# Layer-1 tile counting: pair one-hots split by partition half, key layout and scratch views to match, count copies shared between ScalarE and VectorE

A Trainium2 kernel in raw Bass, reviewed for correctness before it was run.

## The reference

~~~python
import numpy as np
import jax
import jax.numpy as jnp
def _softmax(x, axis=-1):
    return jax.nn.softmax(x, axis=axis)
def _gelu(x):
    return jax.nn.gelu(x, approximate=True)
def _silu(x):
    return jax.nn.silu(x)
def _sigmoid(x):
    return jax.nn.sigmoid(x)
def _layernorm(x, axis=-1, eps=1e-05):
    m = jnp.mean(x, axis=axis, keepdims=True)
    v = jnp.var(x, axis=axis, keepdims=True)
    return (x - m) / jnp.sqrt(v + eps)
def _scatter_add(tgt, idx, src, axis=0):
    return tgt.at[idx].add(src)
def _segment_sum(src, seg, n):
    return jax.ops.segment_sum(src, seg, n)
kernel_name = 'mk_gnn_preln_d2_gnn_r8_390278'
def setup_inputs(seed: int=0):
    np.random.seed(seed)
    _w = jnp.asarray
    def _rec_inputs():
        import jax
        import jax.numpy as jnp
        _gk = jax.random.key(seed)
        x = -8.776e-05 + 1 * jax.random.normal(jax.random.fold_in(_gk, 1), (12500, 64), jnp.float32)
        src = jax.random.randint(jax.random.fold_in(_gk, 2), (400000,), 0, 12500, jnp.int32)
        dst = jax.random.randint(jax.random.fold_in(_gk, 3), (400000,), 0, 12500, jnp.int32)
        _o = jnp.argsort(dst, stable=True)
        src = src[_o]
        dst = dst[_o]
        edge_attr_32 = 0.000167468 + 1.0002 * jax.random.normal(jax.random.fold_in(_gk, 11), (400000, 32), jnp.float32)
        return (x, src, dst, edge_attr_32)
    x, src, dst, edge_attr_32 = _rec_inputs()
    def _L0_gnn_setup():
        import jax, jax.numpy as jnp
        import numpy as np
        EPS = 1e-05
        def _layernorm(x, g, b):
            mu = jnp.mean(x, axis=-1, keepdims=True)
            var = jnp.mean((x - mu) ** 2, axis=-1, keepdims=True)
            return (x - mu) * jax.lax.rsqrt(var + EPS) * g + b
        N, E, IN, ED, OUT = (10000, 160000, 64, 32, 64)
        key = jax.random.key(seed)
        ks = jax.random.split(key, 12)
        def lin(k, fan_in, shape):
            bound = 1.0 / np.sqrt(fan_in)
            return jax.random.uniform(k, shape, jnp.float32, -bound, bound)
        return {'node_features': jax.random.normal(ks[0], (N, IN), jnp.float32), 'edge_index': jax.random.randint(ks[1], (2, E), 0, N, jnp.int64), 'edge_features': jax.random.normal(ks[2], (E, ED), jnp.float32), 'W1': lin(ks[3], IN + ED, (IN + ED, OUT)), 'b1': lin(ks[4], IN + ED, (OUT,)), 'g1': jnp.ones((OUT,), jnp.float32), 'be1': jnp.zeros((OUT,), jnp.float32), 'W2': lin(ks[5], OUT, (OUT, OUT)), 'b2': lin(ks[6], OUT, (OUT,)), 'Wu': lin(ks[7], OUT + IN, (OUT + IN, OUT)), 'bu': lin(ks[8], OUT + IN, (OUT,)), 'gn': jnp.ones((OUT,), jnp.float32), 'bn': jnp.zeros((OUT,), jnp.float32)}
    _L0_gnn_all = _L0_gnn_setup()
    _L0_gnn_in = {k: v for k, v in _L0_gnn_all.items() if k in ('W1', 'b1', 'g1', 'be1', 'W2', 'b2', 'Wu', 'bu', 'gn', 'bn')}
    del _L0_gnn_all
    def _L1_gnn_setup():
        import jax, jax.numpy as jnp
        import numpy as np
        EPS = 0.0
        key = jax.random.key(seed)
        ks = jax.random.split(key, 5)
        N, E, D_IN, D_H, D_OUT = (6250, 100000, 64, 256, 64)
        x = jax.random.normal(ks[0], (N, D_IN), dtype=jnp.float32)
        edge_index = jax.random.randint(ks[1], (2, E), 0, N, dtype=jnp.int64)
        W1 = jax.random.normal(ks[2], (D_IN, D_H), dtype=jnp.float32) * (1.0 / np.sqrt(D_IN))
        b1 = jnp.zeros((D_H,), dtype=jnp.float32)
        W2 = jax.random.normal(ks[3], (D_H, D_OUT), dtype=jnp.float32) * (1.0 / np.sqrt(D_H))
        b2 = jnp.zeros((D_OUT,), dtype=jnp.float32)
        return {'x': x, 'edge_index': edge_index, 'W1': W1, 'b1': b1, 'W2': W2, 'b2': b2}
    _L1_gnn_all = _L1_gnn_setup()
    _L1_gnn_in = {k: v for k, v in _L1_gnn_all.items() if k in ('W1', 'b1', 'W2', 'b2')}
    del _L1_gnn_all
    return {'x': x, 'src': src, 'dst': dst, 'edge_attr_32': edge_attr_32, 'L0_gnn_W1': _L0_gnn_in['W1'], 'L0_gnn_b1': _L0_gnn_in['b1'], 'L0_gnn_g1': _L0_gnn_in['g1'], 'L0_gnn_be1': _L0_gnn_in['be1'], 'L0_gnn_W2': _L0_gnn_in['W2'], 'L0_gnn_b2': _L0_gnn_in['b2'], 'L0_gnn_Wu': _L0_gnn_in['Wu'], 'L0_gnn_bu': _L0_gnn_in['bu'], 'L0_gnn_gn': _L0_gnn_in['gn'], 'L0_gnn_bn': _L0_gnn_in['bn'], 'L1_gnn_W1': _L1_gnn_in['W1'], 'L1_gnn_b1': _L1_gnn_in['b1'], 'L1_gnn_W2': _L1_gnn_in['W2'], 'L1_gnn_b2': _L1_gnn_in['b2']}
def reference(x, src, dst, edge_attr_32, L0_gnn_W1, L0_gnn_b1, L0_gnn_g1, L0_gnn_be1, L0_gnn_W2, L0_gnn_b2, L0_gnn_Wu, L0_gnn_bu, L0_gnn_gn, L0_gnn_bn, L1_gnn_W1, L1_gnn_b1, L1_gnn_W2, L1_gnn_b2):
    import jax
    import jax.numpy as jnp
    def _L0_gnn_ref(node_features, edge_index, edge_features, W1, b1, g1, be1, W2, b2, Wu, bu, gn, bn):
        import jax, jax.numpy as jnp
        import numpy as np
        EPS = 1e-05
        def _layernorm(x, g, b):
            mu = jnp.mean(x, axis=-1, keepdims=True)
            var = jnp.mean((x - mu) ** 2, axis=-1, keepdims=True)
            return (x - mu) * jax.lax.rsqrt(var + EPS) * g + b
        src_idx, tgt_idx = (edge_index[0], edge_index[1])
        N = node_features.shape[0]
        src_feats = node_features[src_idx]
        h = jnp.concatenate([src_feats, edge_features], axis=-1)
        h = jax.nn.silu(_layernorm(h @ W1 + b1, g1, be1))
        messages = jax.nn.silu(h @ W2 + b2)
        agg = jax.ops.segment_sum(messages, tgt_idx, num_segments=N)
        combined = jnp.concatenate([agg, node_features], axis=-1)
        updated = jax.nn.silu(combined @ Wu + bu)
        return _layernorm(updated, gn, bn)
    def _L1_gnn_ref(x, edge_index, W1, b1, W2, b2):
        import jax, jax.numpy as jnp
        import numpy as np
        EPS = 0.0
        src, dst = (edge_index[0], edge_index[1])
        msgs = x[src]
        agg = jax.ops.segment_sum(msgs, dst, num_segments=x.shape[0])
        h = (1.0 + EPS) * x + agg
        h = jnp.maximum(h @ W1 + b1, 0.0)
        return h @ W2 + b2
    edge_index = jnp.stack([src, dst])
    h = jnp.maximum(_layernorm(x, axis=-1), 0.0)
    x = x + _L0_gnn_ref(h, edge_index, edge_attr_32, L0_gnn_W1, L0_gnn_b1, L0_gnn_g1, L0_gnn_be1, L0_gnn_W2, L0_gnn_b2, L0_gnn_Wu, L0_gnn_bu, L0_gnn_gn, L0_gnn_bn)
    h = jnp.maximum(_layernorm(x, axis=-1), 0.0)
    x = x + _L1_gnn_ref(h, edge_index, L1_gnn_W1, L1_gnn_b1, L1_gnn_W2, L1_gnn_b2)
    return x
_drawn_inputs = setup_inputs
def setup_inputs(seed=0):
    import zlib
    import numpy as np
    out = dict(_drawn_inputs(seed))
    spreads = {'L0_gnn_g1': (1.0, 0.2),
     'L0_gnn_be1': (0.0, 0.1),
     'L0_gnn_gn': (1.0, 0.2),
     'L0_gnn_bn': (0.0, 0.1),
     'L1_gnn_b1': (0.0, 0.8),
     'L1_gnn_b2': (0.0, 0.8)}
    factors = {'L0_gnn_bu': 2.668}
    for name, (base, spread) in spreads.items():
        noise = np.random.default_rng([zlib.crc32(name.encode()), seed]).standard_normal(out[name].shape)
        drawn = base * np.exp(spread * noise) if base else spread * noise
        out[name] = jnp.asarray(drawn.astype(out[name].dtype))
    for name, factor in factors.items():
        out[name] = (out[name] * factor).astype(out[name].dtype)
    return out
~~~

## The kernel before

This version passed the check below.

Parts that the change does not touch are left out, as marked.

~~~python
import concourse.bass as bass
from concourse import mybir
from contextlib import ExitStack
def build_gnn(nc, x, src, dst, src_rows, dst_rows, dst_heads, head_cols, edge_quads, W1, b1, g1, be1, W2, b2, Wu, bu, gn, bn, M1, c1, M2, c2, out):
    f32, bf16, i32, i16 = mybir.dt.float32, mybir.dt.bfloat16, mybir.dt.int32, mybir.dt.int16
    ALU = mybir.AluOpType
    ACT = mybir.ActivationFunctionType
    X = mybir.AxisListType.X
    EPS = 1e-5
    N, F = x.shape
    ED = W1.shape[0] - F
    BLOCKS, BC = src.shape[1], src.shape[2]
    EB = 128 * BC
    UN = 4
    ROUNDS = -(-BLOCKS // UN)
    WIN = 40
    WINDOWS = -(-N // WIN)
    H = M1.shape[1]
    HS = H // 128
    TP = max(t for t in range(1, 129) if N % t == 0)
    T = N // TP
    Q = 4
    CH = 20 if T % 20 == 0 else Q
    CHUNKS = T // CH
    BQ = CH // Q
    PAIRS = BC // 2
    QUADS = BC // 4
    COLS = dst_rows.shape[1] - 1
    E = COLS * 128
    SLOTS = 64
    NT = -(-N // 128)
    TILES = 72
    T0 = NT - TILES
    ITER = TILES // 2
    GN = 3
    HEAD = 8
    HQ = 20
    KC = COLS // 125
    KP = COLS // CHUNKS
    GP = 8
    GPS = 64 // GP
    GW = 128
# ... lines 43 to 46 left out
    with ctx:
        def sb(name, shape, dt=f32):
            return ctx.enter_context(nc.sbuf_tensor(name, shape, dt))
# ... lines 50 to 69 left out
        def sem(name):
            return ctx.enter_context(nc.semaphore(name))
        ptab = nc.dram_tensor("layer0_rows", (N, F), f32, kind="Internal").ap()
        htab = nc.dram_tensor("layer1_rows", (N, F), f32, kind="Internal").ap()
        xtab = nc.dram_tensor("residual_rows", (N, F), f32, kind="Internal").ap()
        ktab = nc.dram_tensor("source_keys", (E + SLOTS,), f32, kind="Internal").ap()
# ... lines 76 to 115 left out
        XB = T * F * 4
        UPD = XB + 5 * CH * F * 4 + 2 * Q * TP * 4
        SETUP = UPD + Q * F * 4
        CNT = 2 * GW * T * 2
# ... lines 120 to 130 left out
        upd = view([TP, CH, F])
        rest = view([TP, CH, F])
        again(XB)
        iot = view([128, 128], i32)
        wint = view([128, WIN], i32)
        iol_i = view([128, 256], i32)
        ioh_i = view([128, 4 * T], i32)
        again(XB)
        zn = view([128, UN, BC, F])
        sq = view([128, UN, BC, F])
        msgT = view([128, 2, PAIRS * 128])
        again(XB)
        HB = 3
        hid = view([128, HB, HS, Q * TP])
        again()
        cnt = view([128, 2, GW * T], bf16)
        raw = view([128, 3 * F])
        ohl = view([128, 2, GP // 2, 128, 2], bf16)
        ohk = view([128, 2, GP // 2, 2 * T, 2], bf16)
        keyl = view([128, TILES, 64], bf16)
        keyh = view([128, TILES, 64], bf16)
        again(UPD)
        slot_test = [view([128, 16, SLOTS], bf16) for _ in range(2)]
        buq = view([1, Q, F])
        again(SETUP)
        dst_n1 = view([128, COLS + 1], i32)
        relc = view([128, COLS], bf16)
        part_i = view([128, KP], i32)
        part_f = view([128, KP])
        part_k = view([128, KP, 2], bf16)
        tri = view([128, 128])
        onesm = view([128, 128])
        again(SETUP)
        eq23 = [view([128, COLS], bf16) for _ in range(2)]
        again(SETUP)
        hol = view([125, 2, HQ // 2, 128, 2], bf16)
        hoh = view([125, 2, HQ // 2, NT, 2], bf16)
# ... lines 168 to 187 left out
        ps = ctx.enter_context(nc.psum_tensor("ps", [128, 8, 512], f32))
# ... lines 189 to 198 left out
        NORM = 15
        def wait(eng, semaphore, value):
            if not isinstance(value, int) or value > 0:
                eng.wait_ge(semaphore, value)
        def repeated(eng, count, body, lead=1):
            for g in range(lead):
                body(g)
            with eng.Fori(lead, count) as g:
                body(g)
        turns = {}
        def wait_alone(eng, name):
            if name not in turns:
                turns[name] = sem(f"turns_of_{name}")
            eng.sem_inc(turns[name], 1)
        HALF = 6
        RSTD = 12
# ... lines 215 to 270 left out
        WL = 16 * 23
        KEYS = 7
        eqs = [gat[:, :, :, :].rearrange("p j c f -> p (j c f)").bitcast(bf16)[:, 0:COLS],
               one_hots[:, :].bitcast(bf16)[:, 0:COLS]] + eq23
        with nc.Block() as block:
            @block.sync
            def _(sp):
# ... lines 278 to 280 left out
                sp.dma_start(w1n[F:2 * F, :], W1[0:F, :]).then_inc(s_w, 16)
                sp.dma_start(b1r[:, :], b1.unsqueeze(0)).then_inc(s_w, 16)
                sp.wait_ge(s_const, 2)
                for k in range(2):
# ... lines 285 to 290 left out
                for h in range(HS):
                    sp.dma_start(c1col[:, h:h + 1], c1[h * 128:(h + 1) * 128].unsqueeze(1)).then_inc(s_w, 16)
                for k in range(2):
                    sp.dma_start(gcol[k * F:(k + 1) * F, 0:1], g1.unsqueeze(1)).then_inc(s_w, 16)
                    sp.dma_start(gcol[k * F:(k + 1) * F, 1:2], be1.unsqueeze(1)).then_inc(s_w, 16)
                    sp.dma_start(b2col[k * F:(k + 1) * F, :], b2.unsqueeze(1)).then_inc(s_w, 16)
                for k, row in enumerate((bu, gn, bn, c2), 1):
                    sp.dma_start(rows[:, k, :], row.unsqueeze(0)).then_inc(s_w, 16)
                sp.dma_start(dst_n1[:, :], dst_rows).then_inc(s_dn, 16)
                sp.dma_start(dst_all[:, :, :], dst).then_inc(s_dst, 16)
# ... lines 301 to 305 left out
                sp.wait_ge(s_key, 1)
                sp.dma_start(ktab[E:E + SLOTS].unsqueeze(0), part_f[0:1, 0:SLOTS]).then_inc(s_pz, 16)
                def load_part(g):
                    wait(sp, s_key, 1 + KEYS * g)
# ... lines 310 to 369 left out
            def _(v):
# ... lines 371 to 377 left out
                v.wait_ge(s_iota, 6)
                v.tensor_scalar(ident[:, :], iot[:, :], 0.0, None, ALU.is_equal).then_inc(s_const, 1)
                v.tensor_scalar(identb[:, :], iot[:, :], 0.0, None, ALU.is_equal).then_inc(s_const, 1)
                v.tensor_scalar(tri[:, :], iot[:, :], 0.0, None, ALU.is_gt).then_inc(s_const, 1)
                v.tensor_copy(winf[:, :], wint[:, :]).then_inc(s_const, 1)
                v.tensor_copy(iol[:, :, :].rearrange("p k e -> p (k e)"), iol_i[:, :]).then_inc(s_const, 1)
                v.tensor_copy(ioh[:, :, :].rearrange("p k e -> p (k e)"), ioh_i[:, :]).then_inc(s_const, 1)
                v.tensor_scalar(shift[:, :], number_i[:, :], 64.0, float(T + 1), ALU.is_ge, ALU.mult).then_inc(s_const, 1)
                def chunk(g):
                    v.wait_ge(s_x[g], 16)
# ... lines 388 to 412 left out
                def compare(w):
                    wait(v, s_cnt, w - 3)
                    v.tensor_scalar(eqs[w % 4], relc[:, :], float(w), None, ALU.is_equal).then_inc(s_eq, 1)
                def ordered():
                    v.wait_ge(s_dn, 16)
# ... lines 418 to 437 left out
                def column_keys():
# ... lines 439 to 441 left out
                    for w in range(HEAD):
                        v.tensor_scalar(node[:, w, :], head_k[:, :], float(w), None, ALU.add).then_inc(s_hk, 1)
                    v.wait_ge(s_hk, 1 + HEAD)
                    v.tensor_scalar(node_hi[:, :, :], node[:, :, :], 1.0 / 128, -63.5 / 128, ALU.mult, ALU.add).then_inc(s_hk, 1)
                    v.wait_ge(s_hk, 2 + HEAD)
                    v.tensor_scalar(node_hi[:, :, :], node_hi[:, :, :], float(3 << 22), float(3 << 22),
                                    ALU.add, ALU.subtract).then_inc(s_hk, 1)
                    v.wait_ge(s_hk, 3 + HEAD)
                    v.scalar_tensor_tensor(key_lo[:, :].rearrange("p (w k) -> p w k", w=HEAD), node_hi[:, :, :], -128.0,
                                           node[:, :, :], ALU.mult, ALU.add).then_inc(s_hk, 1)
                    v.tensor_copy(key_hi[:, :], node_hi[:, :, :].rearrange("p w k -> p (w k)")).then_inc(s_hk, 1)
                    v.wait_ge(s_hk, 5 + HEAD)
                def spread(keys, i, n):
                    return keys[:, i * HQ:(i + 1) * HQ].rearrange("p (a b) -> p a b", b=2).unsqueeze(2)\
                        .broadcast_to([125, HQ // 2, n, 2])
                def column_one_hots(i):
                    s = i % 2
                    wait(v, s_hist, i - 1)
                    v.tensor_tensor(hol[:, s, :, :, :], iol[0:125, :, :].unsqueeze(1).broadcast_to([125, HQ // 2, 128, 2]),
                                    spread(key_lo, i, 128), ALU.is_equal).then_inc(s_hoh, 1)
                    v.tensor_tensor(hoh[:, s, :, :, :],
                                    iol[0:125, 0:NT, :].unsqueeze(1).broadcast_to([125, HQ // 2, NT, 2]),
                                    spread(key_hi, i, NT), ALU.is_equal).then_inc(s_hoh, 1)
                    v.wait_ge(s_hoh, 3 * i + 2)
                    v.tensor_tensor(hoh[:, s, :, :, :], hoh[:, s, :, :, :], spread(key_cnt, i, NT), ALU.mult).then_inc(s_hoh, 1)
                chunk(0)
                weights()
# ... lines 469 to 508 left out
            def _(a):
# ... lines 510 to 516 left out
                def columns(g, q):
                    wait(a, s_tr, BQ * g + q + 1)
                    wait(a, s_cT, BQ * g + max(q - 1, 0))
                    wait(a, s_pr, BQ * g + max(q - 1, 0))
                    a.activation(cols[:, q % 2, :], tp[q % 2][:, 0:Q * TP], ACT.Copy).then_inc(s_cp, 1)
                def table_rows(g, q):
                    wait(a, s_pr, BQ * g + q + 1)
                    wait(a, s_ps[q], 16 * g)
                    a.activation(prow[:, q * Q:(q + 1) * Q, :],
                                 mp[q % 2][0:TP, 0:Q * F].rearrange("p (t f) -> p t f", t=Q),
                                 ACT.Copy).then_inc(s_prc, 1)
                def step(g):
                    last = g - 1
# ... lines 530 to 540 left out
                    if g == 1:
                        a.wait_ge(s_srcl, 16)
                        a.activation(src_all[:, :, :], src_raw[:, :, :], ACT.Copy).then_inc(s_src, 1)
                a.wait_ge(s_const, 14)
                for g in range(CHUNKS + 1):
                    step(g)
            @block.tensor
            def _(pe):
# ... lines 549 to 551 left out
                def turn(g, q):
                    wait(pe, s_cp, BQ * g + max(q - 1, 0))
                    for t in range(Q):
                        mm = pe.transpose(tp[q % 2][:, t * TP:(t + 1) * TP], hpad[:, q * Q + t, :],
                                          ident[0:TP, 0:TP])
                    mm.then_inc(s_tr, 1)
                def column_counts(w):
                    pe.wait_ge(s_eq, w + 1)
                    for k in range(KC):
                        mm = pe.matmul(zp[1][0:125, w * KC + k:w * KC + k + 1], eqs[w % 4][:, k * 125:(k + 1) * 125],
                                       one_col[:, :], start=True, stop=True)
                    mm.then_inc(s_cnt, 1)
                def column_products(i):
                    last = HEAD * KC // HQ - 1
                    pe.wait_ge(s_hoh, 3 * i + 3)
                    for q in range(HQ):
                        mm = pe.matmul(zp[0][:, 0:NT], hol[:, i % 2, q // 2, :, q % 2], hoh[:, i % 2, q // 2, :, q % 2],
                                       start=(i == 0 and q == 0), stop=(i == last and q == HQ - 1))
                    mm.then_inc(s_hist, 1)
                beside = {(0, 1 + w): (column_counts, w) for w in range(4)}
                beside.update({(1, 1 + w - 4): (column_counts, w) for w in range(4, HEAD)})
# ... lines 573 to 575 left out
                def chunk(g):
                    wait(pe, s_pad, g + 1)
                    turn(g, 0)
                    for q in range(BQ):
# ... lines 580 to 585 left out
                        for t in range(Q):
                            mm = pe.matmul(mp[q % 2][0:TP, t * F:(t + 1) * F], cols[F:2 * F, q % 2, t * TP:(t + 1) * TP],
                                           w1n[F:2 * F, :], start=False, stop=(t == Q - 1))
                        mm.then_inc(s_pr, 1)
                        if (g, q) in beside:
                            what, i = beside[g, q]
# ... lines 592 to 641 left out
        def block_of(t, n):
            return t[:, n, :] if isinstance(n, int) else t[:, bass.ds(n, 1), :].rearrange("p o c -> p (o c)")
        def load_edges(sp, n, j, done):
            of = edge_quads[n, :, :] if isinstance(n, int) else edge_quads[bass.ds(n, 1), :, :].rearrange("o k e -> (o k) e")
            sp.dma_start(ea[:, j, :, :].rearrange("k q e -> k (q e)"), of).then_inc(done, 16)
        def indices(a, n, half, j):
            return a.activation(idx[:, half, j, :], block_of(src_all, n), ACT.Copy)
# ... lines 649 to 655 left out
        def window_of(v, n):
            b = v.value_load(base_int[0:1, bass.ds(n, 1)], min_val=0, max_val=N)
            return cT[0:F, bass.ds(b, WIN)]
        def add_even(v, to, of):
            return v.tensor_tensor(to, to, of[0:F, 0:WIN], ALU.add)
        def add_odd(v, to, of):
            return v.tensor_tensor(to, to, of[F:2 * F, WIN:2 * WIN], ALU.add)
        def before(j):
            return 1 if j == 0 else 2
        DB = 2 * UN
# ... lines 666 to 671 left out
        def rounds(step, lag):
# ... lines 673 to 676 left out
            for j in range(BLOCKS - whole * DB + lag):
                step(whole, j)
        def flagged(eng):
            return eng.value_load(flag[0:1, 0:1], min_val=0, max_val=1)
        g_idx = sem("l0_index_ready")
# ... lines 682 to 699 left out
        NORMED, TURN, HID, SECOND, FEAT, BACK, MSG, HOT, WSUM, WADD = 6, 8, 9, 10, 11, 12, 13, 12, 14, 15
        EARLY = 1
        AHEAD = 4
# ... lines 703 to 706 left out
        with nc.Block() as block:
# ... lines 708 to 764 left out
            def _(a):
                def squares(e, j):
                    half, q = whole_round(e, j, 1)
                    if in_rounds(q):
                        wait(a, g_z, min(q * UN + UN, BLOCKS) if isinstance(q, int) else q * UN + UN)
                        wait(a, g_red, q)
                        a.activation(sq[:, :, :, :].rearrange("p j c f -> p (j c f)"),
# ... lines 772 to 774 left out
                def step(e, j):
# ... lines 776 to 778 left out
                    if there(n):
                        wait(a, g_t, n + 1)
                        wait(a, g_m, n + 1 - UN)
                        a.activation(hT[:, s, :], tp[(j - HID) % 2][:, 0:PAIRS * 128], ACT.Silu,
                                     bias=gcol[:, 1:2], scale=gcol[:, 0:1]).then_inc(g_h, 1)
                    s, n = lagged(e, j, MSG)
                    if there(n):
# ... lines 786 to 798 left out
            def _(v):
# ... lines 800 to 806 left out
                def chain(e, j, k):
                    _, q = whole_round(e, j, 1)
                    if in_rounds(q):
                        wait(v, g_ra if k else g_red, q * RSTD + k if k else q + 1)
                        rstd_step(v, k, st[:, 0, :], st[:, 1, :], st[:, 2, :]).then_inc(g_ra, 1)
                def z_ready(e, j):
# ... lines 813 to 820 left out
                def sums_added(e, j):
                    s, n = lagged(e, j, WADD)
                    if there(n):
# ... lines 824 to 826 left out
                        to = window_of(v, n)
                        add_even(v, to, of).then_inc(g_even, 1)
                        wait(v, g_even, n + 1)
                        add_odd(v, to, of).then_inc(g_add, 1)
                def normalised(e, j):
                    s, n = lagged(e, j, NORMED)
# ... lines 833 to 869 left out
        def general(layer, table):
# ... lines 871 to 890 left out
            def scalar(a):
                with a.Fori(0, BLOCKS) as n:
                    a.wait_ge(x_done, n + 1)
                    indices(a, n, 0, 0).then_inc(x_idx, 1)
                    if layer == 0:
# ... lines 896 to 898 left out
                        a.activation(hT[:, 0, :], tp[0][:, 0:PAIRS * 128], ACT.Silu,
                                     bias=gcol[:, 1:2], scale=gcol[:, 0:1]).then_inc(x_h, 1)
                        a.wait_ge(x_m, n + 1)
                        messages_by_feature(a, 0).then_inc(x_mt, 1)
                        a.wait_ge(x_bt, n + 1)
                        messages(a, 0).then_inc(x_msg, 1)
            def tensor(pe):
                with pe.Fori(0, BLOCKS) as n:
# ... lines 907 to 920 left out
                    with pe.Fori(0, WINDOWS) as w:
                        k = n * WINDOWS + w
                        pe.wait_ge(x_oh, k + 1)
                        pe.wait_ge(x_add, k + 1)
                        window_sums(pe, 0, msg[:, 0, :, :] if layer == 0 else gat[:, 0, :, :], ag[0]).then_inc(x_sum, 1)
            def vector(v):
                v.sem_inc(x_done, 1)
# ... lines 928 to 1005 left out
        CB = 16
        batches_of_tiles = [range(c * CB, min((c + 1) * CB, TILES)) for c in range(CHUNKS)]
        assert CHUNKS * CB >= TILES
        GB = ITER * GN
# ... lines 1010 to 1012 left out
        far = [t[:, 1024:1024 + GB // 2 * BC] for t in rooms]
        def held(c):
            return rooms[c % 2].bitcast(bf16)[:, 0:CB * 2 * SLOTS].rearrange("p (t k e) -> p t k e", t=CB, e=2)
        with nc.Block() as block:
# ... lines 1017 to 1039 left out
            def _(pe):
                def update(g):
                    for q in range(BQ):
# ... lines 1043 to 1046 left out
                        for t in range(Q):
                            at = (g * CH + q * Q + t) * TP
                            mm = pe.matmul(mp[q % 2][0:TP, t * F:(t + 1) * F], cT[:, at:at + TP], wu[:, :],
                                           start=False, stop=(t == Q - 1))
                        mm.then_inc(u_u, 1)
                def turn_rows(g):
                    wait(pe, u_h, g + 1)
                    for q in range(BQ):
                        wait(pe, u_cp, BQ * g + max(q - 1, 0))
                        for t in range(Q):
                            mm = pe.transpose(tp[q % 2][0:F, t * TP:(t + 1) * TP], prow[:, q * Q + t, :],
                                              ident[0:TP, 0:TP])
                        mm.then_inc(u_t, 1)
                def turn_keys(c):
                    pe.wait_ge(u_key, c + 1)
                    wait(pe, u_kl, 2 * c)
                    wait(pe, u_kh, 2 * c)
                    for k in range(len(batches_of_tiles[c])):
                        for e, to in ((0, zp), (1, ag)):
                            for h in range(2):
                                mm = pe.matmul(to[k // 8][h * 64:(h + 1) * 64, k % 8 * 64:(k % 8 + 1) * 64],
                                               held(c)[:, k, :, e], identb[:, h:128:2], start=True, stop=True)
                    mm.then_inc(u_kt, 1)
                update(0)
                for g in range(CHUNKS):
                    if g + 1 < CHUNKS:
                        update(g + 1)
                    if g > 0:
                        turn_keys(g - 1)
                    turn_rows(g)
                turn_keys(CHUNKS - 1)
            @block.scalar
            def _(a):
                def silu(g, batches):
                    for q in batches:
                        wait(a, u_u, BQ * g + q + 1)
                        wait(a, u_c, 2 * g - 1)
                        a.activation(upd[:, q * Q:(q + 1) * Q, :],
                                     mp[q % 2][0:TP, 0:Q * F].rearrange("p (t f) -> p t f", t=Q),
                                     ACT.Silu).then_inc(u_s, 1)
# ... lines 1087 to 1089 left out
                def high_part(g):
# ... lines 1091 to 1095 left out
                    wait(a, u_h, g + 1)
                    a.activation(parts_of(g)[:, :, 0, :], prow[:, :, :], ACT.Copy).then_inc(u_hi, 1)
                def copy_rows(g):
                    for q in range(BQ):
                        wait(a, u_t, BQ * g + q + 1)
                        a.activation(cT[0:F, g * (CH * TP) + q * Q * TP:g * (CH * TP) + (q + 1) * Q * TP],
                                     tp[q % 2][0:F, 0:Q * TP], ACT.Copy).then_inc(u_cp, 1)
                def middle_part(g):
                    wait(a, u_left, g + 1)
                    a.activation(parts_of(g)[:, :, 1, :], rest[:, :, :], ACT.Copy).then_inc(u_mid, 1)
                def copy_keys(c):
                    wait(a, u_kt, c + 1)
                    n = len(batches_of_tiles[c])
                    for to, of, done in ((keyl, zp, u_kl), (keyh, ag, u_kh)):
                        for i in range(2):
                            lo, hi = 8 * i, min(8 * i + 8, n)
                            if hi > lo:
                                a.activation(to[:, c * CB + lo:c * CB + hi, :],
                                             of[i][:, 0:(hi - lo) * 64].rearrange("p (t j) -> p t j", j=64), ACT.Identity,
                                             bias=shift[:, :] if done is u_kh else 0.0).then_inc(done, 1)
                silu(0, range(BQ))
                square(0, 0)
                for g in range(CHUNKS):
                    if g + 1 < CHUNKS:
                        silu(g + 1, range(2))
                    square(g, 1)
                    if g + 1 < CHUNKS:
                        silu(g + 1, range(2, BQ))
                    if g > 0:
                        middle_part(g - 1)
                    high_part(g)
                    if g + 1 < CHUNKS:
                        square(g + 1, 0)
                    if g > 0:
                        copy_keys(g - 1)
                    copy_rows(g)
                copy_keys(CHUNKS - 1)
                middle_part(CHUNKS - 1)
            @block.vector
            def _(v):
                def mean_of(of, base):
                    v.tensor_reduce(stat[:, 0, :], of, X, ALU.add).then_inc(u_v, 1)
                    v.wait_ge(u_v, base + 1)
                    v.tensor_scalar(stat[:, 1, :], stat[:, 0, :], 1.0 / F, None, ALU.mult).then_inc(u_v, 1)
# ... lines 1140 to 1201 left out
                    wait(sp, u_x, 3 * g + 3)
                    sp.dma_start(xtab_t[:, g * CH:(g + 1) * CH, :], xs[:, g * CH:(g + 1) * CH, :]).then_inc(u_xst, 16)
                    wait(sp, u_h, g + 1)
                    sp.dma_start(htab_t[:, g * CH:(g + 1) * CH, :], prow[:, :, :]).then_inc(u_st, 16)
                for g in range(CHUNKS):
                    chunk(g)
                sp.wait_ge(u_st, 16 * CHUNKS)
                sp.wait_ge(u_xst, 16 * CHUNKS)
        k_idx = sem("l1_index_ready")
        L0_ROWS = ROUNDS * 16 * BC
        k_oh = sem("l1_one_hot_ready")
        k_sum = sem("l1_window_summed")
        k_even = sem("l1_even_sums_added")
        k_add = sem("l1_sums_added")
        d_low = sem("low_one_hots_ready")
        d_key = sem("pair_one_hots_ready")
        d_use = sem("pairs_multiplied")
        d_copy = sem("counts_copied")
        d_sum = sem("tile_summed")
        d_raw = sem("tile_sums_copied")
        d_turn = sem("tile_sums_turned")
        d_add = sem("tile_sums_added")
        built = [ps[:, 2 * k:2 * k + 2, 0:4 * T] for k in range(2)]
        wide = ps[:, 4, 0:3 * F]
        turned = ps[0:F, 5, 0:GW]
        agl = [ps[:, 6 + k, :] for k in range(2)]
        CHS = 16
        FIRST_PART = 2
        SUMS = ({8: 0}, {3: 1, 13: 2})
        NEXT = ({10: 0}, {5: 1, 15: 2})
        HOTS = ({6: 1}, {4: 2, 7: 3})
        ADDS = ({1: -1, 6: 0}, {3: 1})
        TURN_AT, ADD_AT = 4, 5
        SUMMED = (8, CHS + 3, CHS + 13)
        def two(body):
            def both(e):
                body(2 * e, 0, e)
                body(2 * e + 1, 1, e)
            return both
        def tiles(eng, body):
            repeated(eng, ITER - 1, two(body))
            two(body)(ITER - 1)
        def tile_of(t, d):
            return t[:, d, :] if isinstance(d, int) else t[:, bass.ds(d, 1), :].rearrange("p o c -> p (o c)")
        def first(d, n):
            return isinstance(d, int) and d < n
        with nc.Block() as block:
            @block.gpsimd
            def _(pool):
                def step(r, j):
                    n = r * GN + j
                    wait(pool, k_idx, n + 1)
                    wait(pool, k_sum, n - GN + 1)
                    wait_alone(pool, "gpsimd")
                    for c in range(BC):
                        wait(pool, d_use, (r - 1) * (2 * CHS) + SUMMED[j] + 2 + 4 * c // 3)
                        wait_alone(pool, "gpsimd")
                        gather_column(pool, htab, 0, j, c, g_gat[j])
                def both(r):
                    for j in range(GN):
                        step(r, j)
                with pool.If(flagged(pool) == 0):
                    repeated(pool, ITER, both)
            @block.scalar
            def _(a):
                def index(r, j):
                    n = r * GN + j
                    wait(a, k_sum, n - GN + 1)
                    indices(a, n, 0, j).then_inc(k_idx, 1)
                def raw_sums(d):
                    wait(a, d_sum, d + 1)
                    wait(a, d_turn, d)
                    a.activation(raw[:, :], wide, ACT.Copy).then_inc(d_raw, 1)
                def tile(d, s, e):
                    for ch in range(CHS):
                        wait(a, d_use, d * CHS + ch + 1)
                        if ch == 0:
                            wait(a, d_sum, d - 1)
                        a.activation(cnt[0:TP, s, ch * 8 * T:(ch + 1) * 8 * T].rearrange("p (b k) -> p b k", b=2),
                                     built[ch % 2][0:TP, :, :], ACT.Copy).then_inc(d_copy, 1)
                        if ch == 0 and not first(d, 2):
                            raw_sums(d - 2)
                        if ch in NEXT[s] and not (isinstance(e, int) and e == ITER - 1):
                            index(e + 1, NEXT[s][ch])
                with a.If(flagged(a) == 0):
                    for j in range(GN):
                        index(0, j)
                    tiles(a, tile)
                    raw_sums(TILES - 2)
                    raw_sums(TILES - 1)
            @block.tensor
            def _(pe):
                def sums(r, j):
                    n = r * GN + j
                    wait(pe, g_gat[j], r * (16 * BC) + L0_ROWS + 16 * BC)
                    wait(pe, k_oh, n + 1)
                    wait(pe, k_add, n + 1 - before(j))
                    window_sums(pe, j, gat[:, j, :, :], agl[j % 2]).then_inc(k_sum, 1)
                def product(d, s, lo, hi):
                    if lo == 0:
                        wait(pe, d_copy, (d + 1) * CHS)
                        wait(pe, d_raw, d)
                    for t in range(lo, hi):
                        mm = pe.matmul(wide, cnt[0:TP, s, t:t + (GW - 1) * T + 1:T],
                                       hparts[:, t, :, :].rearrange("p k f -> p (k f)"), start=(t == 0), stop=(t == T - 1))
                    if hi == T:
                        mm.then_inc(d_sum, 1)
                def turn(d):
                    wait(pe, d_raw, d + 1)
                    wait(pe, d_add, d)
                    for k in range(3):
                        mm = pe.matmul(turned, raw[:, k * F:(k + 1) * F], ident[:, :], start=(k == 0), stop=(k == 2))
                    mm.then_inc(d_turn, 1)
                def pairs(d, ch):
                    wait(pe, d_copy, d * CHS + ch - 1)
                    if ch % 2 == 0:
                        wait(pe, d_key, d * GPS + ch // 2 + 1)
                    for i in range(4):
                        k = (ch % 2) * 4 + i
                        mm = pe.matmul(built[ch % 2][:, i // 2, (i % 2) * 2 * T:(i % 2 + 1) * 2 * T],
                                       ohl[:, ch // 2 % 2, k // 2, :, k % 2], ohk[:, ch // 2 % 2, k // 2, :, k % 2],
                                       start=True, stop=True)
                    mm.then_inc(d_use, 1)
                def tile(d, s, e):
                    for ch in range(CHS):
                        pairs(d, ch)
                        if ch == TURN_AT and not first(d, 2):
                            turn(d - 2)
                        if ch in SUMS[s]:
                            sums(e, SUMS[s][ch])
                        if ch >= FIRST_PART and not first(d, 1):
                            parts = CHS - FIRST_PART
                            product(d - 1, 1 - s, (ch - FIRST_PART) * T // parts, (ch - FIRST_PART + 1) * T // parts)
                with pe.If(flagged(pe) == 0):
                    tiles(pe, tile)
                    turn(TILES - 2)
                    product(TILES - 1, 1, 0, T)
                    turn(TILES - 1)
            @block.vector
            def _(v):
# ... lines 1342 to 1350 left out
                    to = window_of(v, n)
                    add_even(v, to, agl[j % 2]).then_inc(k_even, 1)
                    v.wait_ge(k_even, n + 1)
                    add_odd(v, to, agl[j % 2]).then_inc(k_add, 1)
                def add_tile(d, blocks):
                    wait(v, d_turn, d + 1)
                    wait(v, k_add, blocks)
                    wait(v, d_add, d)
                    at = (T0 + d) * 128
                    to = cT[0:F, at:at + GW] if isinstance(d, int) else cT[0:F, bass.ds(at, GW)]
                    v.tensor_tensor(to, to, turned, ALU.add).then_inc(d_add, 1)
                def spread(keys, d, g, n):
                    return tile_of(keys, d)[:, g * GP:(g + 1) * GP].rearrange("p (a b) -> p a b", b=2).unsqueeze(2)\
                        .broadcast_to([128, GP // 2, n, 2])
                def one_hot_pairs(d, g):
                    wait(v, d_use, (d * GPS + g - 1) * 2)
                    v.tensor_tensor(ohl[:, g % 2, :, :, :], iol[:, :, :].unsqueeze(1).broadcast_to([128, GP // 2, 128, 2]),
                                    spread(keyl, d, g, 128), ALU.is_equal).then_inc(d_low, 1)
                    v.tensor_tensor(ohk[:, g % 2, :, :, :], ioh[:, :, :].unsqueeze(1).broadcast_to([128, GP // 2, 2 * T, 2]),
                                    spread(keyh, d, g, 2 * T), ALU.is_equal).then_inc(d_key, 1)
                def tile(d, s, e):
                    for g in range(GPS):
                        one_hot_pairs(d, g)
                        if g in ADDS[s]:
                            j = ADDS[s][g]
                            if j >= 0:
                                add_block(e, j, d - 1 if g > ADD_AT else d - 2)
                            elif not first(e, 1):
                                add_block(e - 1, GN - 1, d - 2)
                        if g == ADD_AT and not first(d, 2):
                            add_tile(d - 2, e * GN + (0 if s == 0 else 2))
                        if g in HOTS[s]:
                            j = HOTS[s][g]
                            if j < GN:
                                hots(e, j)
                            elif not (isinstance(e, int) and e == ITER - 1):
                                hots(e + 1, 0)
                with v.If(flagged(v) == 0):
                    hots(0, 0)
                    tiles(v, tile)
                    add_block(ITER - 1, GN - 1, TILES - 2)
                    add_tile(TILES - 2, ITER * GN)
# ... lines 1393 to 1403 left out
        BATCHES = T // Q
# ... lines 1405 to 1409 left out
        with nc.Block() as block:
# ... lines 1411 to 1418 left out
            def _(pe):
                def second(q, b):
                    wait(pe, e_r, HS * b + HS)
                    wait(pe, e_x, b + 1 - slot_back(q, 2))
                    for t in range(Q):
                        for h in range(HS):
                            mm = pe.matmul(op[q % 2][:, t * F:(t + 1) * F], hid[:, q % HB, h, t * TP:(t + 1) * TP],
                                           m2[:, h, :], start=(h == 0), stop=(h == HS - 1))
                    mm.then_inc(e_o, 1)
                def chunk(g):
                    for q, b in batches(g):
                        wait(pe, e_r, HS * (b + 1 - slot_back(q, HB)))
                        for h in range(HS):
                            pe.matmul(hp[q % HB][h], m1[:, h * 128:(h + 1) * 128],
                                      cT[0:F, bass.ds(b * (Q * TP), Q * TP)], start=True, stop=True).then_inc(e_h, 1)
                        if not (isinstance(b, int) and b == 0):
                            second((q - 1) % BQ, b - 1)
# ... lines 1436 to 1438 left out
            def _(a):
                def chunk(g):
                    for q, b in batches(g):
                        wait(a, e_o, b + 1 - slot_back(q, HB))
                        for h in range(HS):
                            wait(a, e_h, HS * b + h + 1)
                            a.activation(hid[:, q % HB, h, :], hp[q % HB][h], ACT.Relu,
                                         bias=c1col[:, h:h + 1]).then_inc(e_r, 1)
                repeated(a, CHUNKS, chunk)
            @block.vector
# ... lines 1449 to 1466 left out
BLOCK_COLUMNS = 8
INPUTS = ["x", "src", "dst", "src_rows", "dst_rows", "dst_heads", "head_cols", "edge_quads", "L0_gnn_W1", "L0_gnn_b1", "L0_gnn_g1", "L0_gnn_be1", "L0_gnn_W2", "L0_gnn_b2",
          "L0_gnn_Wu", "L0_gnn_bu", "L0_gnn_gn", "L0_gnn_bn", "L1_gnn_W1", "L1_gnn_b1", "L1_gnn_W2", "L1_gnn_b2"]
def kernel(x, src, dst, edge_attr_32, **weights):
# ... lines 1471 to 1473 left out
    E, ED = edge_attr_32.shape
# ... lines 1475 to 1493 left out
    args = [nc.dram_tensor(f"in_{n}", arrays[n].shape, mybir.dt.from_np(arrays[n].dtype), kind="ExternalInput").ap()
            for n in INPUTS]
    out = nc.dram_tensor("out", arrays["x"].shape, mybir.dt.float32, kind="ExternalOutput").ap()
# ... lines 1497 to 1500 left out
~~~

## The change

The change cheapens the per-tile edge counting of layer 1. The two 64-slot halves of a key column are multiplied by separate 64-row matmuls into separate PSUM banks. The high-key one-hot therefore needs only T columns instead of 2*T, and the keys need no shift. The identity view that turns the keys is reordered to match the new node order, and VectorE takes over two of the sixteen count copies per tile under its own semaphore.

~~~diff
--- before.py
+++ after.py
@@ -145,9 +145,9 @@
         again()
         cnt = view([128, 2, GW * T], bf16)
         raw = view([128, 3 * F])
         ohl = view([128, 2, GP // 2, 128, 2], bf16)
-        ohk = view([128, 2, GP // 2, 2 * T, 2], bf16)
+        ohk = view([128, 2, GP // 2, T, 2], bf16)
         keyl = view([128, TILES, 64], bf16)
         keyh = view([128, TILES, 64], bf16)
         again(UPD)
         slot_test = [view([128, 16, SLOTS], bf16) for _ in range(2)]
@@ -1064,9 +1064,10 @@
                     for k in range(len(batches_of_tiles[c])):
                         for e, to in ((0, zp), (1, ag)):
                             for h in range(2):
                                 mm = pe.matmul(to[k // 8][h * 64:(h + 1) * 64, k % 8 * 64:(k % 8 + 1) * 64],
-                                               held(c)[:, k, :, e], identb[:, h:128:2], start=True, stop=True)
+                                               held(c)[:, k, :, e], identb[:, :].rearrange("p (c h i) -> p c h i", h=2, i=4)[:, :, h, :],
+                                               start=True, stop=True)
                     mm.then_inc(u_kt, 1)
                 update(0)
                 for g in range(CHUNKS):
                     if g + 1 < CHUNKS:
@@ -1110,10 +1111,10 @@
                         for i in range(2):
                             lo, hi = 8 * i, min(8 * i + 8, n)
                             if hi > lo:
                                 a.activation(to[:, c * CB + lo:c * CB + hi, :],
-                                             of[i][:, 0:(hi - lo) * 64].rearrange("p (t j) -> p t j", j=64), ACT.Identity,
-                                             bias=shift[:, :] if done is u_kh else 0.0).then_inc(done, 1)
+                                             of[i][:, 0:(hi - lo) * 64].rearrange("p (t j) -> p t j", j=64),
+                                             ACT.Copy).then_inc(done, 1)
                 silu(0, range(BQ))
                 square(0, 0)
                 for g in range(CHUNKS):
                     if g + 1 < CHUNKS:
@@ -1216,8 +1217,9 @@
         d_low = sem("low_one_hots_ready")
         d_key = sem("pair_one_hots_ready")
         d_use = sem("pairs_multiplied")
         d_copy = sem("counts_copied")
+        d_vcopy = sem("counts_copied_by_vector")
         d_sum = sem("tile_summed")
         d_raw = sem("tile_sums_copied")
         d_turn = sem("tile_sums_turned")
         d_add = sem("tile_sums_added")
@@ -1231,8 +1233,9 @@
         NEXT = ({10: 0}, {5: 1, 15: 2})
         HOTS = ({6: 1}, {4: 2, 7: 3})
         ADDS = ({1: -1, 6: 0}, {3: 1})
         TURN_AT, ADD_AT = 4, 5
+        COPIED_BY_VECTOR = (2, 10)
         SUMMED = (8, CHS + 3, CHS + 13)
         def two(body):
             def both(e):
                 body(2 * e, 0, e)
@@ -1240,10 +1243,17 @@
             return both
         def tiles(eng, body):
             repeated(eng, ITER - 1, two(body))
             two(body)(ITER - 1)
+        def chunk_copied(eng, d, ch):
+            if ch in COPIED_BY_VECTOR:
+                wait(eng, d_vcopy, d * len(COPIED_BY_VECTOR) + sum(k <= ch for k in COPIED_BY_VECTOR))
+            else:
+                wait(eng, d_copy, d * (CHS - len(COPIED_BY_VECTOR)) + sum(k not in COPIED_BY_VECTOR for k in range(ch + 1)))
         def tile_of(t, d):
             return t[:, d, :] if isinstance(d, int) else t[:, bass.ds(d, 1), :].rearrange("p o c -> p (o c)")
+        def chunk_of(s, ch):
+            return cnt[0:TP, s, ch * 8 * T:(ch + 1) * 8 * T].rearrange("p (b k) -> p b k", b=2)
         def first(d, n):
             return isinstance(d, int) and d < n
         with nc.Block() as block:
             @block.gpsimd
@@ -1273,13 +1283,13 @@
                     wait(a, d_turn, d)
                     a.activation(raw[:, :], wide, ACT.Copy).then_inc(d_raw, 1)
                 def tile(d, s, e):
                     for ch in range(CHS):
-                        wait(a, d_use, d * CHS + ch + 1)
-                        if ch == 0:
-                            wait(a, d_sum, d - 1)
-                        a.activation(cnt[0:TP, s, ch * 8 * T:(ch + 1) * 8 * T].rearrange("p (b k) -> p b k", b=2),
-                                     built[ch % 2][0:TP, :, :], ACT.Copy).then_inc(d_copy, 1)
+                        if ch not in COPIED_BY_VECTOR:
+                            wait(a, d_use, d * CHS + ch + 1)
+                            if ch == 0:
+                                wait(a, d_sum, d - 1)
+                            a.activation(chunk_of(s, ch), built[ch % 2][0:TP, :, :], ACT.Copy).then_inc(d_copy, 1)
                         if ch == 0 and not first(d, 2):
                             raw_sums(d - 2)
                         if ch in NEXT[s] and not (isinstance(e, int) and e == ITER - 1):
                             index(e + 1, NEXT[s][ch])
@@ -1298,9 +1308,10 @@
                     wait(pe, k_add, n + 1 - before(j))
                     window_sums(pe, j, gat[:, j, :, :], agl[j % 2]).then_inc(k_sum, 1)
                 def product(d, s, lo, hi):
                     if lo == 0:
-                        wait(pe, d_copy, (d + 1) * CHS)
+                        wait(pe, d_copy, (d + 1) * (CHS - len(COPIED_BY_VECTOR)))
+                        wait(pe, d_vcopy, (d + 1) * len(COPIED_BY_VECTOR))
                         wait(pe, d_raw, d)
                     for t in range(lo, hi):
                         mm = pe.matmul(wide, cnt[0:TP, s, t:t + (GW - 1) * T + 1:T],
                                        hparts[:, t, :, :].rearrange("p k f -> p (k f)"), start=(t == 0), stop=(t == T - 1))
@@ -1312,16 +1323,20 @@
                     for k in range(3):
                         mm = pe.matmul(turned, raw[:, k * F:(k + 1) * F], ident[:, :], start=(k == 0), stop=(k == 2))
                     mm.then_inc(d_turn, 1)
                 def pairs(d, ch):
-                    wait(pe, d_copy, d * CHS + ch - 1)
+                    if ch > 1:
+                        chunk_copied(pe, d, ch - 2)
+                    elif not first(d, 1):
+                        chunk_copied(pe, d - 1, ch + CHS - 2)
                     if ch % 2 == 0:
                         wait(pe, d_key, d * GPS + ch // 2 + 1)
                     for i in range(4):
                         k = (ch % 2) * 4 + i
-                        mm = pe.matmul(built[ch % 2][:, i // 2, (i % 2) * 2 * T:(i % 2 + 1) * 2 * T],
-                                       ohl[:, ch // 2 % 2, k // 2, :, k % 2], ohk[:, ch // 2 % 2, k // 2, :, k % 2],
-                                       start=True, stop=True)
+                        for h in range(2):
+                            node = slice(h * 64, h * 64 + 64)
+                            mm = pe.matmul(built[ch % 2][:, h, i * T:(i + 1) * T], ohl[node, ch // 2 % 2, k // 2, :, k % 2],
+                                           ohk[node, ch // 2 % 2, k // 2, :, k % 2], start=True, stop=True)
                     mm.then_inc(d_use, 1)
                 def tile(d, s, e):
                     for ch in range(CHS):
                         pairs(d, ch)
@@ -1365,13 +1380,18 @@
                 def one_hot_pairs(d, g):
                     wait(v, d_use, (d * GPS + g - 1) * 2)
                     v.tensor_tensor(ohl[:, g % 2, :, :, :], iol[:, :, :].unsqueeze(1).broadcast_to([128, GP // 2, 128, 2]),
                                     spread(keyl, d, g, 128), ALU.is_equal).then_inc(d_low, 1)
-                    v.tensor_tensor(ohk[:, g % 2, :, :, :], ioh[:, :, :].unsqueeze(1).broadcast_to([128, GP // 2, 2 * T, 2]),
-                                    spread(keyh, d, g, 2 * T), ALU.is_equal).then_inc(d_key, 1)
+                    v.tensor_tensor(ohk[:, g % 2, :, :, :], ioh[:, 0:T, :].unsqueeze(1).broadcast_to([128, GP // 2, T, 2]),
+                                    spread(keyh, d, g, T), ALU.is_equal).then_inc(d_key, 1)
                 def tile(d, s, e):
                     for g in range(GPS):
                         one_hot_pairs(d, g)
+                        if 2 * g - 2 in COPIED_BY_VECTOR:
+                            ch = 2 * g - 2
+                            wait(v, d_use, d * CHS + ch + 1)
+                            wait(v, d_sum, d - 1)
+                            v.tensor_copy(chunk_of(s, ch), built[ch % 2][0:TP, :, :]).then_inc(d_vcopy, 1)
                         if g in ADDS[s]:
                             j = ADDS[s][g]
                             if j >= 0:
                                 add_block(e, j, d - 1 if g > ADD_AT else d - 2)
~~~

## The check

The check is the build for the chip, then a run in the instruction-level simulator with its race detector on. The run must end, and the outputs must be finite and agree with the reference within bounds. The ways it can end:

A. it passes
B. a data race: two accesses to the same memory (SBUF, PSUM or DRAM) that nothing orders, a PSUM bank conflict among them
C. a semaphore race: a wait that different increments can meet, or an increment or clear that is not ordered with a wait and can change what the wait sees
D. deadlock or hang: instructions wait on each other for ever, whether the build finds the cycle, the simulator stops, or the run times out
E. NaN or inf turns up in an output or on the way
F. wrong values: finite, but they differ from the reference by more than the check allows
G. a read of memory that was never written or still holds another tile's data, or an access out of bounds
H. the build refuses the kernel: no space, an operand or instruction that the hardware rules do not allow, or a check of the builder such as low-precision accumulation
I. the chip stops the program with an error

## The review, before the run

Sizes used below: N=12500, TP=125, T=100, CH=20, CHUNKS=5, BQ=5, TILES=72, CHS=16.

**Node order: safe.** `built[ch % 2][:, h, i * T:(i + 1) * T]` puts half h, column i at cnt position `ch*8 + h*4 + i`. The identity view `"p (c h i) -> p c h i"` sends node `c*8 + h*4 + i` to key column `c*4 + i` of half h. These agree.

**Dropping the shift: safe.** Unshifted lower-half keys already matched the first T entries of `ioh`. Empty slots fell outside the range in both halves.

**PSUM: safe.** The row tiles at partitions 0 and 64 write different banks. Four outputs of 100 fp32 fit one bank. Every matmul is a complete `start=True, stop=True` group. Row start 64 with K=64 is already used through `cols[F:2 * F, ...]`.

**Copy counts: safe.**
- ScalarE makes 14 increments per tile and VectorE 2.
- `chunk_copied` gives `14d+8` for chunk 8, `2d+1` for chunk 2, and `14(d-1)+13` for chunk 14 of the previous tile.
- `product` waits for `14(d+1)` and `2(d+1)`. Each semaphore has one incrementing engine.
- Before writing `cnt`, VectorE waits `d_sum >= d-1`, so product d-2 has finished reading.

**Deadlock: none found.** At g=2 VectorE waits for chunk 2, which needs group 1 keys and ScalarE's copy of chunk 0. At g=6 it waits for chunk 10, which needs group 5. All of these come earlier.

**Operand shapes: small doubt.** The moving operand is now `[128,16,4]` against a `[64,64]` output. The element counts match.

**Scratch placement: least trusted.** `ohk` shrinks from 6400 to 3200 bytes, so `keyl` and `keyh`, laid out after it, move down. Taking `again()` as offset 0:
- `cnt` ends at 51200, `raw` at 51968, `ohl` at 56064.
- `ohk` used to end at 62464 and now ends at 59264, which is where `keyl` begins.
- `UPD = 25600 + 25600 + 4000 = 55200`. After `again(UPD)`, the two `slot_test` views (2048 bytes each) end at 59296. `buq` takes 59296 to 60320.

Before the change, `keyl` at 62464 cleared both. Now its first 32 bytes lie on the tail of `slot_test[1]`, and its next 1024 bytes on partition 0 lie on `buq`. `keyl` is not a layer-1-only buffer: `copy_keys` fills it inside the update block, where the other two belong.

- **`buq`.** It should be the bias row in the hidden lines of `update`, read for every chunk.
  - `copy_keys(0)` waits `u_kt >= 1`, so it follows the reads of `update(0)` to `update(2)`.
  - `turn_rows(1)` at q=2 waits `u_cp >= 6`, which ScalarE posts after `copy_keys(0)`. `update(3)` is therefore ordered behind the overwrite.
  - This pair is ordered, but chunks 3 and 4 take key bits as their bias. Those bits are finite and grossly wrong.
- **`slot_test[1]`.** It appears to be the odd-batch mask, used around batch 1.
  - `copy_keys(0)` depends on `u_key >= 1`, which is batch 0 only, and on ScalarE's earlier `wait(a, u_h, g + 1)` for g=1.
  - `held(1)` is the other room, so batch 1 needs no wait on `turn_keys(0)`.
  - If the mask work runs on GpSimd, or on VectorE too late for ScalarE's waits to cover it, nothing orders it with ScalarE's write of `keyl` tile 0. The lag of `turn_keys(g - 1)` and `middle_part(g - 1)` suggests this late position.
  - The race detector would then stop the run before any output is compared. If the mask work precedes `u_h`, only wrong values remain.

The hidden `view` code could round offsets, but rounding to 32 or 64 bytes does not separate these ranges.

Chances: A 6%, B 52%, C 1%, D 2%, E 2%, F 32%, G 2%, H 3%, I 0%.

Forecast: B

## The result

The version failed with a data race.

~~~text
RaceCondition: Single-core race (core 0)
WRITE(node_buffers) without proper synchronization with prior op WRITE(node_buffers) which is DVE instruction #3505, but this WRITE is only synchronized with DVE instructions through #3503.
Prior Instruction I-41260 : DVE TensorTensor wait:S[node_edges_gathered1]>=256 out=[dt.bfloat16@node_buffers_set+28624:[[41752, 128], [1, 1024]]] in=[dt.bfloat16@iol_set:[[256, 128], [0, 16], [2, 64]], dt.float32@deg_set+42:[[98, 128], [1, 16], [0, 64]]] op=AluOpType.is_lt  update:S[slots_compared]++1
Current Instruction I-40948 : ACT Activation wait:S[keys_transposed]>=1 out=[dt.bfloat16@node_buffers_set+29632:[[41752, 128], [1, 512]]] in=[dt.float32@ps_set:[[4096, 128], [1, 512]], 0, 1, 0] func=ActivationFunctionType.Copy  update:S[low_keys_copied]++1
~~~

## The repair

A later version passed the same check. Against the failing version:

~~~diff
--- before.py
+++ after.py
@@ -141,18 +141,19 @@
         msgT = view([128, 2, PAIRS * 128])
         again(XB)
         HB = 3
         hid = view([128, HB, HS, Q * TP])
         again()
         cnt = view([128, 2, GW * T], bf16)
         raw = view([128, 3 * F])
         ohl = view([128, 2, GP // 2, 128, 2], bf16)
         ohk = view([128, 2, GP // 2, T, 2], bf16)
+        view([128, 2, GP // 2, T, 2], bf16)
         keyl = view([128, TILES, 64], bf16)
         keyh = view([128, TILES, 64], bf16)
         again(UPD)
         slot_test = [view([128, 16, SLOTS], bf16) for _ in range(2)]
         buq = view([1, Q, F])
         again(SETUP)
         dst_n1 = view([128, COLS + 1], i32)
         relc = view([128, COLS], bf16)
         part_i = view([128, KP], i32)
~~~

## Why

The fault is the shorter `ohk` line. `view` hands out scratch bytes one after another, so shrinking one view moves every later view in the same run:

- `cnt` takes 2·128·100·2 = 51200 bytes per partition, `raw` ends at 51968 and `ohl` at 56064.
- `ohk = view([128, 2, GP // 2, T, 2], bf16)` is 3200 bytes instead of 6400. `keyl` therefore starts at 59264, where it used to start at 62464.
- After `again(UPD)`, with UPD = 55200, `slot_test[0]` takes 55200 to 57248 and `slot_test[1]` takes 57248 to 59296. `buq` follows, to 60320.

The tool's offsets, counted in bf16 elements, agree. The prior write starts at 28624, which is byte 57248, and is 1024 elements long: all of `slot_test[1]`. The current write starts at 29632, which is byte 59264, and is 512 elements long: tiles 0 to 7 of `keyl`. They share bytes 59264 to 59296 in every partition. Those are elements 1008 to 1023 of the slot mask and the first 16 entries of `keyl` tile 0.

The trips can be counted out. The ACT instruction is a Copy that waits for `keys_transposed` at 1 and raises `low_keys_copied`, with 512 elements: the first half of `copy_keys(0)` into `keyl`. The DVE instruction compares against `deg` from column 42. With NT = 98 and T0 = 26, column 42 is T0 + CB, the first tile of batch 1. So the keys of batch 0 can be copied out while the slot mask of batch 1 is being built.

Nothing orders the two. The one wait inside `copy_keys(0)` is for `u_kt`, which follows `turn_keys(0)`, which follows `u_key` at 1, a statement about batch 0. ScalarE's earlier waits, such as `u_h` for chunk 1, do not reach the mask write either. Batch 1 sits in the other room and need not wait for `turn_keys(0)`. The message gives the same picture: ACT is known to be behind the DVE only through #3503, and the mask write is #3505.

While the views were apart, this overlap in time was harmless. `cnt`, `raw`, `ohl` and `ohk` are used in the layer-1 loops shown. `keyl` and `keyh` are already filled inside the update block, so they must stay clear of what that block uses.

The repair adds one unnamed view of 2·4·100·2·2 = 3200 bytes after `ohk`. `keyl` returns to 62464, above `slot_test[1]` (59296) and `buq` (60320). `keyh` ends at 80896, inside the 83504-byte row that the tool's stride of 41752 bf16 elements gives. This is a cure and does not merely silence the check: the two buffers no longer share a byte, so no order between them is needed. It also removes the overlap with `buq`.

Every other line of the change is the same in the version that passed: the split matmuls in `pairs`, the reordered `identb` view, the dropped shift, `chunk_copied`, `d_vcopy` and the VectorE copies. None of them causes this failure.

The evidence does not settle which DVE instruction #3503 is. It also does not show how much of the output the overlap would have spoilt. The key copy also covers `buq` on partition 0. If the hidden lines of `update` read `buq` as the bias row, chunks 3 and 4 would use key bits, even in a run without the race. No run shows that.

## On a chip

The fault can do harm on a chip. The architecture page of the Trainium skill says that engines run in parallel and that unsynchronised access to the same memory is a real hazard; by the code, for these two writes, in each partition either 16 key entries become 0/1 mask values or 16 mask entries become keys, depending on which of the two lands last. By the arithmetic, the key copy also covers `buq`, which no timing would prevent; its effect was not run.

## The review in hindsight

The review named the cause and the letter. The deciding step was to recompute the scratch offsets of views that the change does not edit but moves: "Now its first 32 bytes lie on the tail of `slot_test[1]`". The tool's two offsets confirm that figure to the byte.

It then asked which waits stand between the two writers and found one that speaks of batch 0, "`copy_keys(0)` depends on `u_key >= 1`, which is batch 0 only", and ScalarE's earlier wait on `u_h` for g=1. The wait printed on the ACT instruction, `keys_transposed` at 1, is the `u_kt` wait that follows from the first.

It left one condition open, whether the mask is written on GpSimd, or on VectorE too late for ScalarE's waits to cover it. Those lines are left out, and the run closed the point: the writer is DVE, beyond what ACT had synchronised with. That open condition is why wrong values kept 32% beside the race's 52%.

The `buq` finding is a second consequence of the same move. On the assumption that `update` is its reader, it was rightly treated as ordered, and so as a matter of values and not of a race. The items it called safe were all carried unchanged into the version that passed.

## What to carry to other kernels

When a view in a hand-packed scratch area shrinks or grows, recompute the byte range of every view laid out after it, and compare these with all other overlays of the same area. Look first for views that are filled in an earlier phase than their neighbours in the list, as `keyl` is here. Where two ranges meet, list the waits of both writers and ask which batch or trip each wait speaks of; a wait on batch 0 by itself says nothing about the work of batch 1. Ask too whether the data of each view is still needed when the other is written, because a wait that orders the writers does not mend an overlap of live data.
